# A change to a kernel

A Trainium2 kernel in raw Bass. Each change is traced through the code before it is run; then its result is given, and at the end why.

## The inputs

From the reference program:

~~~python
kernel_name = 'mk_adaln_ffn_d1_seqx_r4_d0a503'
~~~

The reference program's inputs, by name, type and shape:

~~~text
x: float32 [32, 64, 1024]
cond_128: float32 [32, 128]
L0_cond_W0: float32 [128, 128]
L0_cond_b0: float32 [128]
L0_cond_W1: float32 [128, 128]
L0_cond_b1: float32 [128]
L0_cond_W2: float32 [128, 8]
L0_cond_b2: float32 [8]
L0_cond_weight: float32 [8, 64, 64, 1]
L0_cond_bias_k: float32 [8, 64]
L0_ffn_up: float32 [16, 64, 256]
L0_ffn_down: float32 [16, 256, 64]
L0_ffn_perm: int32 [1024]
~~~

## The kernel

This version passes the check below.

~~~python
import concourse.bass as bass
from concourse import mybir
from contextlib import ExitStack
B, CH, D = 32, 64, 1024
H, DH, M = 16, 64, 256
E_IN, HID, K = 128, 128, 8
P = 128
TOK = B * CH
TW = 512
QT = TOK // TW
CHUNKS = D // P
TILES = CHUNKS * QT
PAIRS = TW // P
HEADS = P // DH
MC = M // P
RING = 2 * QT
LAG = 2
OB = CH // 16
ROWS = D * QT
C_EMB = 0
C_W0 = C_EMB + B
C_W1 = C_W0 + HID
C_W2 = C_W1 + HID
C_B0 = C_W2 + K
C_B1 = C_B0 + 1
C_B2 = C_B1 + 1
C_ID = C_B2 + K
C_SEL = C_ID + P
C_COND = C_SEL + 16
C_BK = C_COND
C_WK = C_BK + OB
C_ALL = C_WK + OB * P
def adaln_ffn(nc, xt, perm, packed, up_l, down_l, out):
    f32, f32r, i32 = mybir.dt.float32, mybir.dt.float32r, mybir.dt.int32
    ALU, ACT, AX = mybir.AluOpType, mybir.ActivationFunctionType, mybir.AxisListType
    ctx = ExitStack()
    with ctx:
        def sb(name, shape, dt=f32):
            return ctx.enter_context(nc.sbuf_tensor(name, shape, dt))
        def sem(name):
            return ctx.enter_context(nc.semaphore(name))
        cond = sb("cond", [P, C_ALL])
        h1 = sb("h1", [P, B])
        h2 = sb("h2", [P, B])
        logits = sb("logits", [B, K])
        top = sb("top", [B, 1])
        neg_top = sb("neg_top", [B, 1])
        expd = sb("expd", [B, K])
        total = sb("total", [B, 1])
        inv_total = sb("inv_total", [B, 1])
        att_rep = sb("att_rep", [B, K, 16])
        att_sel = sb("att_sel", [P, B, 16])
        bias_lhs = sb("bias_lhs", [P, OB, P])
        mix_w = sb("mix_w", [P, B // 2, 2, CH])
        mix_b = sb("mix_b", [P, B, CH])
        perm_sb = sb("perm_sb", [P, CHUNKS], i32)
        idx_all = sb("idx_all", [P, CHUNKS, QT], i32)
        idx = sb("idx", [P, RING], i32)
        g = sb("g", [P, RING, TW])
        xp = sb("xp", [P, 2, TW])
        t = sb("t", [P, 2, TW])
        ts = sb("ts", [P, 2, HEADS, TW], f32r)
        hid = sb("hid", [P, 2, MC, HEADS, TW])
        up_raw = sb("up_raw", [P, 2, HEADS, M])
        up_hi = sb("up_hi", [P, 2, HEADS, M], f32r)
        up_lo = sb("up_lo", [P, 2, HEADS, M], f32r)
        dn = sb("dn", [P, 2, HEADS, MC, DH])
        ps = ctx.enter_context(nc.psum_tensor("ps", [P, 8, TW], f32))
        HB, XB, TB, YB = 0, 4, 5, 6
        s_perm, s_cond, s_experts = sem("s_perm"), sem("s_cond"), sem("s_experts")
        s_idx_all, s_idx, s_passed = sem("s_idx_all"), sem("s_idx"), sem("s_passed")
        s_zero = sem("s_zero")
        s_cmm, s_cact, s_cdve = sem("s_cmm"), sem("s_cact"), sem("s_cdve")
        s_aggw, s_aggb, s_mixw, s_mixb = sem("s_aggw"), sem("s_aggb"), sem("s_mixw"), sem("s_mixb")
        s_gathered = [sem(f"s_gathered{r}") for r in range(RING)]
        s_scattered = [sem(f"s_scattered{r}") for r in range(RING)]
        s_up = [sem(f"s_up{r}") for r in range(2)]
        s_dn = [sem(f"s_dn{r}") for r in range(2)]
        s_up_hi, s_up_split = sem("s_up_hi"), sem("s_up_split")
        s_trans, s_xp = sem("s_trans"), sem("s_xp")
        s_mix, s_t = sem("s_mix"), sem("s_t")
        s_hi, s_lo = sem("s_hi"), sem("s_lo")
        s_upped, s_gelu = sem("s_upped"), sem("s_gelu")
        s_down, s_final = sem("s_down"), sem("s_final")
        def steps(eng, step):
            for r in range(-3, 0):
                step(0, r)
            with eng.Fori(0, TILES - 2 * RING + 1, RING) as base:
                for r in range(RING):
                    step(base, r)
            for r in range(RING):
                step(TILES - RING, r)
        def exists(base, r):
            return not isinstance(base, int) or 0 <= base + r < TILES
        block = ctx.enter_context(nc.Block())
        @block.sync
        def _(sp):
            sp.dma_start(perm_sb[:, :], perm).then_inc(s_perm, 16)
            sp.dma_start(cond[:, 0:C_COND], packed[:, 0:C_COND]).then_inc(s_cond, 16)
            def load(up_row, down_row, r):
                for half in range(2):
                    sp.dma_start(up_raw[half * DH:(half + 1) * DH, r, :, :].rearrange("p e m -> p (e m)"),
                                 up_l[bass.ds(up_row, DH), :]).then_inc(s_up[r], 16)
                sp.dma_start(dn[:, r, :, :, :].rearrange("p e c d -> p (e c d)"),
                             down_l[bass.ds(down_row, P), :]).then_inc(s_dn[r], 16)
            sp.dma_start(cond[:, C_COND:C_ALL], packed[:, C_COND:C_ALL]).then_inc(s_experts, 16)
            for r in range(2):
                load(r * DH, r * P, r)
            with sp.Fori(2, CHUNKS - 1, 2) as chunk:
                for r in range(2):
                    sp.wait_ge(s_down, (chunk + (r - 1)) * QT)
                    load((chunk + r) * DH, (chunk + r) * P, r)
        @block.gpsimd
        def _(pool):
            nc.gpsimd.memset(mix_w[:, :, :, :], 0.0).then_inc(s_zero, 1)
            pool.wait_ge(s_idx_all, QT)
            nc.gpsimd.tensor_copy(idx[:, :], idx_all[:, 0:2, :].rearrange("p c q -> p (c q)")).then_inc(s_idx, 1)
            pool.wait_ge(s_idx, 1)
            def gather(r):
                pool.indirect_dma_start(out=g[:, r, :], out_offset=None, in_=xt,
                                        in_offset=bass.IndirectOffsetOnAxis(ap=idx[:, r:r + 1], axis=0),
                                        ).then_inc(s_gathered[r], 16)
            def split(base, c):
                r = c % 2
                pool.wait_ge(s_up[r], (base + c - r) * 16 + 32)
                if not isinstance(base, int) or base + c >= 2:
                    pool.wait_ge(s_upped, (base + (c - 1)) * QT * MC)
                    pool.sem_inc(s_passed, 1)
                nc.gpsimd.tensor_copy(up_hi[:, r, :, :], up_raw[:, r, :, :]).then_inc(s_up_hi, 1)
                pool.wait_ge(s_up_hi, base + c + 1)
                nc.gpsimd.tensor_tensor(up_lo[:, r, :, :], up_raw[:, r, :, :], up_hi[:, r, :, :].bitcast(f32),
                                        ALU.subtract).then_inc(s_up_split, 1)
            for r in range(RING):
                gather(r)
            split(0, 0)
            split(0, 1)
            def scatter(base, r):
                slot = r % RING
                pool.wait_ge(s_final, base + r + 1)
                pool.sem_inc(s_passed, 1)
                pool.indirect_dma_start(out=out,
                                        out_offset=bass.IndirectOffsetOnAxis(ap=idx[:, slot:slot + 1], axis=0),
                                        in_=g[:, slot, :], in_offset=None).then_inc(s_scattered[slot], 16)
            def refill(base, r):
                pool.wait_ge(s_scattered[r], base * (16 // RING) + 16)
                nc.gpsimd.tensor_copy(idx[:, r:r + 1], idx_flat[:, bass.ds(base + (RING + r), 1)]).then_inc(s_idx, 1)
                pool.wait_ge(s_idx, base + (r + 2))
                pool.sem_inc(s_passed, 1)
                gather(r)
            idx_flat = idx_all[:, :, :].rearrange("p c q -> p (c q)")
            for r in range(LAG):
                scatter(0, r)
            with pool.Fori(0, TILES - 2 * RING + 1, RING) as base:
                for r in range(RING):
                    scatter(base, r + LAG)
                    refill(base, r)
                    if r % QT == 1:
                        split(base // QT, 2 + r // QT)
            for r in range(LAG, RING):
                scatter(TILES - RING, r)
            for r in range(RING):
                pool.wait_ge(s_scattered[r], (TILES // RING) * 16)
        @block.scalar
        def _(act):
            b0, b1 = cond[:, C_B0:C_B0 + 1], cond[:, C_B1:C_B1 + 1]
            act.wait_ge(s_cmm, 1)
            nc.scalar.activation(h1[:, :], ps[:, YB, 0:B], ACT.Gelu, bias=b0).then_inc(s_cact, 1)
            act.wait_ge(s_cmm, 2)
            nc.scalar.activation(h2[:, :], ps[:, YB, 64:64 + B], ACT.Gelu, bias=b1).then_inc(s_cact, 1)
            act.wait_ge(s_cdve, 2)
            nc.scalar.activation(expd[:, :], logits[:, :], ACT.Exp, bias=neg_top[:, :],
                                 accum_out=total[:, :]).then_inc(s_cact, 1)
            act.wait_ge(s_zero, 1)
            act.wait_ge(s_aggw, 1)
            nc.scalar.activation(mix_w[DH:P, :, 1, :].rearrange("p a (n o) -> p n a o", n=OB),
                                 ps[DH:P, 0:OB, :].rearrange("p n (a h o) -> p n a h o", h=2, o=16)[:, :, :, 1, :],
                                 ACT.Copy).then_inc(s_mixw, 1)
            act.wait_ge(s_aggb, 1)
            nc.scalar.activation(mix_b[:, :, CH // 2:CH].rearrange("p b (n o) -> p n b o", o=16),
                                 ps[:, OB // 2:OB, :].rearrange("p n (b o) -> p n b o", o=16),
                                 ACT.Copy).then_inc(s_mixb, 1)
            def hi(base, r, e):
                if not exists(base, r):
                    return
                act.wait_ge(s_t, base + r + 1)
                if not isinstance(base, int) or base + r >= 2:
                    act.wait_ge(s_upped, (base + (r - 1)) * MC)
                rows = slice(e * DH, (e + 1) * DH)
                nc.scalar.activation(ts[rows, r % 2, e, :], t[rows, r % 2, :], ACT.Copy).then_inc(s_hi, 1)
            def gelu(base, r, c):
                if not exists(base, r):
                    return
                act.wait_ge(s_upped, (base + r) * MC + c + 1)
                if not isinstance(base, int) or base + r >= 2:
                    act.wait_ge(s_down, (base + (r - 1)))
                nc.scalar.activation(hid[:, r % 2, c, :, :], ps[:, HB + 2 * c:HB + 2 * c + 2, :],
                                     ACT.Gelu).then_inc(s_gelu, 1)
            def step(base, r):
                hi(base, r + 2, 1)
                gelu(base, r + 1, 1)
                hi(base, r + 3, 0)
                gelu(base, r + 2, 0)
            steps(act, step)
        @block.vector
        def _(dve):
            dve.wait_ge(s_perm, 16)
            for q in range(QT):
                nc.vector.tensor_scalar(idx_all[:, :, q], perm_sb[:, :], QT, q, ALU.mult, ALU.add).then_inc(s_idx_all, 1)
            dve.wait_ge(s_cmm, 3)
            nc.vector.tensor_tensor(logits[:, :], ps[0:B, YB, 128:128 + K], cond[0:B, C_B2:C_B2 + K],
                                    ALU.add).then_inc(s_cdve, 1)
            dve.wait_ge(s_cdve, 1)
            nc.vector.tensor_reduce(neg_top[:, :], logits[:, :], AX.X, ALU.max, negate=True).then_inc(s_cdve, 1)
            dve.wait_ge(s_cact, 3)
            nc.vector.reciprocal(inv_total[:, :], total[:, :]).then_inc(s_cdve, 1)
            dve.wait_ge(s_cdve, 3)
            nc.vector.tensor_scalar(att_rep[:, :, :], expd[:, :].rearrange("p (k a) -> p k a", a=1).broadcast_to((B, K, 16)),
                                    inv_total[:, :], None, ALU.mult).then_inc(s_cdve, 1)
            dve.wait_ge(s_experts, 16)
            nc.vector.tensor_copy(bias_lhs[:, :, :],
                                  cond[:, C_BK:C_BK + OB].rearrange("p (n a) -> p n a", a=1).broadcast_to((P, OB, P))).then_inc(s_cdve, 1)
            dve.wait_ge(s_cmm, 4)
            nc.vector.tensor_tensor(att_sel[:, :, :],
                                    ps[:, YB, 192:192 + B].rearrange("p (b a) -> p b a", a=1).broadcast_to((P, B, 16)),
                                    cond[:, C_SEL:C_SEL + 16].rearrange("p (a o) -> p a o", a=1).broadcast_to((P, B, 16)),
                                    ALU.mult).then_inc(s_cdve, 1)
            dve.wait_ge(s_zero, 1)
            dve.wait_ge(s_aggw, 1)
            nc.vector.tensor_copy(mix_w[0:DH, :, 0, :].rearrange("p a (n o) -> p n a o", n=OB),
                                  ps[0:DH, 0:OB, :].rearrange("p n (a h o) -> p n a h o", h=2, o=16)[:, :, :, 0, :]
                                  ).then_inc(s_mixw, 1)
            dve.wait_ge(s_aggb, 1)
            nc.vector.tensor_copy(mix_b[:, :, 0:CH // 2].rearrange("p b (n o) -> p n b o", o=16),
                                  ps[:, 0:OB // 2, :].rearrange("p n (b o) -> p n b o", o=16)
                                  ).then_inc(s_mixb, 1)
            def take_xp(base, r):
                if not exists(base, r):
                    return
                dve.wait_ge(s_trans, base + r + 1)
                if not isinstance(base, int) or base + r >= 2:
                    dve.wait_ge(s_mix, base + (r - 1))
                nc.vector.tensor_copy(xp[:, r % 2, :], ps[:, XB, :]).then_inc(s_xp, 1)
            def take_t(base, r):
                if not exists(base, r):
                    return
                q = r % QT
                if isinstance(base, int) and base + r == 0:
                    dve.wait_ge(s_mixb, 2)
                dve.wait_ge(s_mix, base + r + 1)
                if not isinstance(base, int) or base + r >= 2:
                    dve.wait_ge(s_hi, (base + (r - 1)) * HEADS)
                bq = B // QT
                nc.vector.tensor_tensor(t[:, r % 2, :], ps[:, TB, :],
                                        mix_b[:, q * bq:(q + 1) * bq, :].rearrange("p b o -> p (b o)"),
                                        ALU.add).then_inc(s_t, 1)
            def lo(base, r, e):
                if not exists(base, r):
                    return
                dve.wait_ge(s_hi, (base + r) * HEADS + e + 1)
                rows = slice(e * DH, (e + 1) * DH)
                other = slice((1 - e) * DH, (2 - e) * DH)
                nc.vector.tensor_tensor(ts[other, r % 2, e, :], t[rows, r % 2, :], ts[rows, r % 2, e, :].bitcast(f32),
                                        ALU.subtract).then_inc(s_lo, 1)
            def final(base, r):
                if not exists(base, r):
                    return
                dve.wait_ge(s_down, base + r + 1)
                nc.vector.tensor_tensor(g[:, r % RING, :], ps[:, YB + r % 2, :], g[:, r % RING, :],
                                        ALU.add).then_inc(s_final, 1)
            def step(base, r):
                final(base, r)
                take_xp(base, r + 3)
                lo(base, r + 2, 1)
                take_t(base, r + 3)
                lo(base, r + 3, 0)
            steps(dve, step)
        @block.tensor
        def _(pe):
            ident = cond[:, C_ID:C_ID + P]
            pe.wait_ge(s_cond, 16)
            nc.tensor.matmul(ps[:, YB, 0:B], cond[:, C_W0:C_W0 + HID], cond[:, C_EMB:C_EMB + B],
                             start=True, stop=True).then_inc(s_cmm, 1)
            pe.wait_ge(s_cact, 1)
            nc.tensor.matmul(ps[:, YB, 64:64 + B], cond[:, C_W1:C_W1 + HID], h1[:, :],
                             start=True, stop=True).then_inc(s_cmm, 1)
            pe.wait_ge(s_cact, 2)
            nc.tensor.matmul(ps[0:B, YB, 128:128 + K], h2[:, :], cond[:, C_W2:C_W2 + K],
                             start=True, stop=True).then_inc(s_cmm, 1)
            pe.wait_ge(s_cdve, 4)
            nc.tensor.matmul(ps[:, YB, 192:192 + B], att_rep[:, :, :].rearrange("p k a -> p (k a)"),
                             cond[0:B, C_ID:C_ID + B], start=True, stop=True).then_inc(s_cmm, 1)
            pe.wait_ge(s_experts, 16)
            pe.wait_ge(s_cdve, 6)
            rhs = att_sel[:, :, :].rearrange("p b o -> p (b o)")
            for n in range(OB):
                last = nc.tensor.matmul(ps[:, n, :], cond[:, C_WK + n * P:C_WK + (n + 1) * P], rhs,
                                        start=True, stop=True)
            last.then_inc(s_aggw, 1)
            pe.wait_ge(s_mixw, 2)
            for n in range(OB):
                last = nc.tensor.matmul(ps[:, n, :], bias_lhs[:, n, :], rhs, start=True, stop=True)
            last.then_inc(s_aggb, 1)
            def trans(base, r):
                if not exists(base, r):
                    return
                slot = r % RING
                pe.wait_ge(s_gathered[slot], (base + (r - slot)) * (16 // RING) + 16)
                if not isinstance(base, int) or base + r >= 1:
                    pe.wait_ge(s_xp, base + r)
                for a in range(PAIRS):
                    last = nc.tensor.transpose(ps[:, XB, a * P:(a + 1) * P], g[:, slot, a * P:(a + 1) * P], ident)
                last.then_inc(s_trans, 1)
            def mix(base, r):
                if not exists(base, r):
                    return
                pe.wait_ge(s_xp, base + r + 1)
                if not isinstance(base, int) or base + r >= 1:
                    pe.wait_ge(s_t, base + r)
                for a in range(PAIRS):
                    pair = (r % QT) * PAIRS + a
                    last = nc.tensor.matmul(ps[:, TB, a * P:(a + 1) * P], xp[:, r % 2, a * P:(a + 1) * P],
                                            mix_w[:, pair, :, :].rearrange("p h o -> p (h o)"),
                                            start=True, stop=True)
                last.then_inc(s_mix, 1)
            def up(base, r, c):
                if not exists(base, r):
                    return
                w = (r % RING) // QT
                if c == 0:
                    pe.wait_ge(s_lo, (base + r + 1) * HEADS)
                    if r % QT == 0:
                        pe.wait_ge(s_up_split, (base // QT) + (r // QT + 1))
                if not isinstance(base, int) or base + r >= 1:
                    pe.wait_ge(s_gelu, (base + (r - 1)) * MC + c + 1)
                for e in range(HEADS):
                    for n, wt in enumerate((up_hi, up_lo)):
                        last = nc.tensor.matmul(ps[:, HB + 2 * c + e, :], wt[:, w, e, c * P:(c + 1) * P],
                                                ts[:, r % 2, e, :], start=(n == 0), stop=(n == 1))
                last.then_inc(s_upped, 1)
            def down(base, r, c):
                if not exists(base, r):
                    return
                slot = r % RING
                w = slot // QT
                if c == 0:
                    if r % QT == 0:
                        pe.wait_ge(s_dn[w], (base + (r - slot)) * (16 // RING) + 16)
                    if not isinstance(base, int) or base + r >= 2:
                        pe.wait_ge(s_final, base + (r - 1))
                pe.wait_ge(s_gelu, (base + r) * MC + c + 1)
                for e in range(HEADS):
                    last = nc.tensor.matmul(ps[e * DH:(e + 1) * DH, YB + r % 2, :], dn[:, w, e, c, :],
                                            hid[:, r % 2, c, e, :], start=(c == 0), stop=(c == MC - 1))
                if c == MC - 1:
                    last.then_inc(s_down, 1)
            def step(base, r):
                down(base, r, 1)
                trans(base, r + 3)
                up(base, r + 1, 1)
                down(base, r + 1, 0)
                if exists(base, r + 3) and isinstance(base, int) and base + r + 3 == 0:
                    pe.wait_ge(s_mixw, 2)
                mix(base, r + 3)
                if exists(base, r + 2) and isinstance(base, int) and base + r + 2 == 0:
                    pe.wait_ge(s_mixb, 2)
                up(base, r + 2, 0)
            steps(pe, step)
def kernel(**inputs):
    import numpy as np
    import concourse.bacc as bacc
    from concourse import mybir as mb
    from concourse.bass_utils import run_bass_kernel_spmd
    a = {name: np.asarray(v) for name, v in inputs.items()}
    xt = np.ascontiguousarray(a["x"].reshape(TOK, D).T).reshape(ROWS, TW)
    perm = np.ascontiguousarray(a["L0_ffn_perm"].reshape(CHUNKS, P).T)
    bcast = lambda v: np.broadcast_to(v, (P,) + v.shape)
    experts = a["L0_cond_weight"].reshape(K, OB, 16, CH).transpose(0, 2, 1, 3).reshape(P, OB, 1, CH)
    bias_k = a["L0_cond_bias_k"].reshape(K, OB, 16).transpose(0, 2, 1).reshape(P, OB)
    packed = np.concatenate([
        a["cond_128"].T, a["L0_cond_W0"], a["L0_cond_W1"], a["L0_cond_W2"],
        a["L0_cond_b0"].reshape(P, 1), a["L0_cond_b1"].reshape(P, 1), bcast(a["L0_cond_b2"]),
        np.eye(P, dtype=np.float32), np.tile(np.eye(16, dtype=np.float32), (K, 1)),
        bias_k, np.broadcast_to(experts, (P, OB, 2, CH)).reshape(P, OB * P),
    ], axis=1)
    up_l = np.ascontiguousarray(a["L0_ffn_up"].reshape(CHUNKS, HEADS, DH, M).transpose(0, 2, 1, 3)).reshape(CHUNKS * DH, HEADS * M)
    down_l = np.ascontiguousarray(a["L0_ffn_down"].reshape(CHUNKS, HEADS, MC, P, DH).transpose(0, 3, 1, 2, 4)).reshape(CHUNKS * P, HEADS * MC * DH)
    nc = bacc.Bacc("TRN2", target_bir_lowering=False, num_devices=1)
    arrays, args = {}, []
    for name, v in (("xt", xt), ("perm", perm), ("packed", packed), ("up_l", up_l), ("down_l", down_l)):
        arrays[name] = v
        args.append(nc.dram_tensor(name, v.shape, mb.dt.from_np(v.dtype), kind="ExternalInput").ap())
    out = nc.dram_tensor("out", (ROWS, TW), mb.dt.float32, kind="ExternalOutput").ap()
    adaln_ffn(nc, *args, out)
    r = run_bass_kernel_spmd(nc, [arrays], core_ids=[0])
    got = r.results[0]["out"]
    return np.ascontiguousarray(got.reshape(D, TOK).T).reshape(B, CH, D)
~~~

## The check

Each version is built for the chip and then run in the instruction-level simulator with its race detector on. The run must end, and the outputs must be finite and agree with the reference within bounds. A version can fail by a data race, a semaphore race, a deadlock, NaN or inf, wrong values, a read of memory that it has not written, or a refusal by the build. The simulator fills memory that was never written with NaN and refuses most reads of bytes that still belong to an earlier tile.

## Change 1, to the kernel above

~~~diff
--- before.py
+++ after.py
@@ -10,7 +10,8 @@
 QT = TOK // TW
 CHUNKS = D // P
 TILES = CHUNKS * QT
-PAIRS = TW // P
+BQ = B // QT
+PAIRS = BQ // 2
 HEADS = P // DH
 MC = M // P
 RING = 2 * QT
@@ -46,6 +47,7 @@
         top = sb("top", [B, 1])
         neg_top = sb("neg_top", [B, 1])
         expd = sb("expd", [B, K])
+        warm = sb("warm", [1, 1])
         total = sb("total", [B, 1])
         inv_total = sb("inv_total", [B, 1])
         att_rep = sb("att_rep", [B, K, 16])
@@ -71,6 +73,7 @@
         s_idx_all, s_idx, s_passed = sem("s_idx_all"), sem("s_idx"), sem("s_passed")
         s_zero = sem("s_zero")
         s_cmm, s_cact, s_cdve = sem("s_cmm"), sem("s_cact"), sem("s_cdve")
+        s_sel = sem("s_sel")
         s_aggw, s_aggb, s_mixw, s_mixb = sem("s_aggw"), sem("s_aggb"), sem("s_mixw"), sem("s_mixb")
         s_gathered = [sem(f"s_gathered{r}") for r in range(RING)]
         s_scattered = [sem(f"s_scattered{r}") for r in range(RING)]
@@ -83,15 +86,19 @@
         s_upped, s_gelu = sem("s_upped"), sem("s_gelu")
         s_down, s_final = sem("s_down"), sem("s_final")
         def steps(eng, step):
-            for r in range(-3, 0):
+            for r in range(-2, 3):
                 step(0, r)
             with eng.Fori(0, TILES - 2 * RING + 1, RING) as base:
-                for r in range(RING):
+                for r in range(3, RING + 3):
                     step(base, r)
-            for r in range(RING):
+            for r in range(3, RING + 1):
                 step(TILES - RING, r)
         def exists(base, r):
             return not isinstance(base, int) or 0 <= base + r < TILES
+        def first(base, r):
+            return r if isinstance(base, int) and base == 0 else None
+        agg_w = ps[:, YB, :].rearrange("p (n a h o) -> p n a h o", n=OB, h=2, o=16)
+        agg_b = ps[:, YB + 1, :].rearrange("p (n b o) -> p n b o", n=OB, o=16)
         block = ctx.enter_context(nc.Block())
         @block.sync
         def _(sp):
@@ -132,7 +139,8 @@
                                         ALU.subtract).then_inc(s_up_split, 1)
             for r in range(RING):
                 gather(r)
-            split(0, 0)
+                if r == 3:
+                    split(0, 0)
             split(0, 1)
             def scatter(base, r):
                 slot = r % RING
@@ -154,7 +162,7 @@
                 for r in range(RING):
                     scatter(base, r + LAG)
                     refill(base, r)
-                    if r % QT == 1:
+                    if r % QT == 2:
                         split(base // QT, 2 + r // QT)
             for r in range(LAG, RING):
                 scatter(TILES - RING, r)
@@ -164,21 +172,22 @@
         def _(act):
             b0, b1 = cond[:, C_B0:C_B0 + 1], cond[:, C_B1:C_B1 + 1]
             act.wait_ge(s_cmm, 1)
-            nc.scalar.activation(h1[:, :], ps[:, YB, 0:B], ACT.Gelu, bias=b0).then_inc(s_cact, 1)
+            nc.scalar.activation(h1[:, :], ps[:, HB, 0:B], ACT.Gelu, bias=b0).then_inc(s_cact, 1)
             act.wait_ge(s_cmm, 2)
-            nc.scalar.activation(h2[:, :], ps[:, YB, 64:64 + B], ACT.Gelu, bias=b1).then_inc(s_cact, 1)
+            nc.scalar.activation(h2[:, :], ps[:, HB, 64:64 + B], ACT.Gelu, bias=b1).then_inc(s_cact, 1)
             act.wait_ge(s_cdve, 2)
             nc.scalar.activation(expd[:, :], logits[:, :], ACT.Exp, bias=neg_top[:, :],
                                  accum_out=total[:, :]).then_inc(s_cact, 1)
-            act.wait_ge(s_zero, 1)
-            act.wait_ge(s_aggw, 1)
-            nc.scalar.activation(mix_w[DH:P, :, 1, :].rearrange("p a (n o) -> p n a o", n=OB),
-                                 ps[DH:P, 0:OB, :].rearrange("p n (a h o) -> p n a h o", h=2, o=16)[:, :, :, 1, :],
-                                 ACT.Copy).then_inc(s_mixw, 1)
-            act.wait_ge(s_aggb, 1)
-            nc.scalar.activation(mix_b[:, :, CH // 2:CH].rearrange("p b (n o) -> p n b o", o=16),
-                                 ps[:, OB // 2:OB, :].rearrange("p n (b o) -> p n b o", o=16),
-                                 ACT.Copy).then_inc(s_mixb, 1)
+            nc.scalar.activation(warm[:, :], warm[:, :], ACT.Gelu)
+            def take_mix(q):
+                if q == 0:
+                    act.wait_ge(s_zero, 1)
+                act.wait_ge(s_aggw, q + 1)
+                nc.scalar.activation(mix_w[DH:P, q * PAIRS:(q + 1) * PAIRS, 1, :].rearrange("p a (n o) -> p n a o", n=OB),
+                                     agg_w[DH:P, :, :, 1, :], ACT.Copy).then_inc(s_mixw, 1)
+                act.wait_ge(s_aggb, q + 1)
+                nc.scalar.activation(mix_b[:, q * BQ:(q + 1) * BQ, :].rearrange("p b (n o) -> p n b o", n=OB),
+                                     agg_b, ACT.Copy).then_inc(s_mixb, 1)
             def hi(base, r, e):
                 if not exists(base, r):
                     return
@@ -196,10 +205,14 @@
                 nc.scalar.activation(hid[:, r % 2, c, :, :], ps[:, HB + 2 * c:HB + 2 * c + 2, :],
                                      ACT.Gelu).then_inc(s_gelu, 1)
             def step(base, r):
-                hi(base, r + 2, 1)
-                gelu(base, r + 1, 1)
-                hi(base, r + 3, 0)
-                gelu(base, r + 2, 0)
+                if first(base, r) in (-1, 0, 1):
+                    take_mix(r + 1)
+                hi(base, r + 1, 0)
+                hi(base, r + 1, 1)
+                gelu(base, r, 0)
+                gelu(base, r, 1)
+                if first(base, r) == 1:
+                    take_mix(3)
             steps(act, step)
         @block.vector
         def _(dve):
@@ -207,7 +220,7 @@
             for q in range(QT):
                 nc.vector.tensor_scalar(idx_all[:, :, q], perm_sb[:, :], QT, q, ALU.mult, ALU.add).then_inc(s_idx_all, 1)
             dve.wait_ge(s_cmm, 3)
-            nc.vector.tensor_tensor(logits[:, :], ps[0:B, YB, 128:128 + K], cond[0:B, C_B2:C_B2 + K],
+            nc.vector.tensor_tensor(logits[:, :], ps[0:B, HB, 128:128 + K], cond[0:B, C_B2:C_B2 + K],
                                     ALU.add).then_inc(s_cdve, 1)
             dve.wait_ge(s_cdve, 1)
             nc.vector.tensor_reduce(neg_top[:, :], logits[:, :], AX.X, ALU.max, negate=True).then_inc(s_cdve, 1)
@@ -220,19 +233,17 @@
             nc.vector.tensor_copy(bias_lhs[:, :, :],
                                   cond[:, C_BK:C_BK + OB].rearrange("p (n a) -> p n a", a=1).broadcast_to((P, OB, P))).then_inc(s_cdve, 1)
             dve.wait_ge(s_cmm, 4)
-            nc.vector.tensor_tensor(att_sel[:, :, :],
-                                    ps[:, YB, 192:192 + B].rearrange("p (b a) -> p b a", a=1).broadcast_to((P, B, 16)),
-                                    cond[:, C_SEL:C_SEL + 16].rearrange("p (a o) -> p a o", a=1).broadcast_to((P, B, 16)),
-                                    ALU.mult).then_inc(s_cdve, 1)
-            dve.wait_ge(s_zero, 1)
-            dve.wait_ge(s_aggw, 1)
-            nc.vector.tensor_copy(mix_w[0:DH, :, 0, :].rearrange("p a (n o) -> p n a o", n=OB),
-                                  ps[0:DH, 0:OB, :].rearrange("p n (a h o) -> p n a h o", h=2, o=16)[:, :, :, 0, :]
-                                  ).then_inc(s_mixw, 1)
-            dve.wait_ge(s_aggb, 1)
-            nc.vector.tensor_copy(mix_b[:, :, 0:CH // 2].rearrange("p b (n o) -> p n b o", o=16),
-                                  ps[:, 0:OB // 2, :].rearrange("p n (b o) -> p n b o", o=16)
-                                  ).then_inc(s_mixb, 1)
+            def select(q):
+                nc.vector.tensor_tensor(att_sel[:, q * BQ:(q + 1) * BQ, :],
+                                        ps[:, HB, 192 + q * BQ:192 + (q + 1) * BQ].rearrange("p (b a) -> p b a", a=1).broadcast_to((P, BQ, 16)),
+                                        cond[:, C_SEL:C_SEL + 16].rearrange("p (a o) -> p a o", a=1).broadcast_to((P, BQ, 16)),
+                                        ALU.mult).then_inc(s_sel, 1)
+            def take_mix(q):
+                if q == 0:
+                    dve.wait_ge(s_zero, 1)
+                dve.wait_ge(s_aggw, q + 1)
+                nc.vector.tensor_copy(mix_w[0:DH, q * PAIRS:(q + 1) * PAIRS, 0, :].rearrange("p a (n o) -> p n a o", n=OB),
+                                      agg_w[0:DH, :, :, 0, :]).then_inc(s_mixw, 1)
             def take_xp(base, r):
                 if not exists(base, r):
                     return
@@ -244,14 +255,13 @@
                 if not exists(base, r):
                     return
                 q = r % QT
-                if isinstance(base, int) and base + r == 0:
-                    dve.wait_ge(s_mixb, 2)
+                if isinstance(base, int) and base + r < QT:
+                    dve.wait_ge(s_mixb, r + 1)
                 dve.wait_ge(s_mix, base + r + 1)
                 if not isinstance(base, int) or base + r >= 2:
                     dve.wait_ge(s_hi, (base + (r - 1)) * HEADS)
-                bq = B // QT
                 nc.vector.tensor_tensor(t[:, r % 2, :], ps[:, TB, :],
-                                        mix_b[:, q * bq:(q + 1) * bq, :].rearrange("p b o -> p (b o)"),
+                                        mix_b[:, q * BQ:(q + 1) * BQ, :].rearrange("p b o -> p (b o)"),
                                         ALU.add).then_inc(s_t, 1)
             def lo(base, r, e):
                 if not exists(base, r):
@@ -268,38 +278,57 @@
                 nc.vector.tensor_tensor(g[:, r % RING, :], ps[:, YB + r % 2, :], g[:, r % RING, :],
                                         ALU.add).then_inc(s_final, 1)
             def step(base, r):
-                final(base, r)
-                take_xp(base, r + 3)
-                lo(base, r + 2, 1)
-                take_t(base, r + 3)
-                lo(base, r + 3, 0)
+                if first(base, r) == -2:
+                    select(0)
+                if first(base, r) in (-1, 0, 1):
+                    take_mix(r + 1)
+                take_t(base, r + 1)
+                if first(base, r) in (-2, -1):
+                    take_xp(base, r + 2)
+                lo(base, r + 1, 0)
+                lo(base, r + 1, 1)
+                if first(base, r) not in (-2, -1):
+                    take_xp(base, r + 2)
+                if first(base, r) == -2:
+                    for q in range(1, QT):
+                        select(q)
+                if first(base, r) == 1:
+                    take_mix(3)
+                final(base, r - 1)
             steps(dve, step)
         @block.tensor
         def _(pe):
             ident = cond[:, C_ID:C_ID + P]
             pe.wait_ge(s_cond, 16)
-            nc.tensor.matmul(ps[:, YB, 0:B], cond[:, C_W0:C_W0 + HID], cond[:, C_EMB:C_EMB + B],
+            nc.tensor.matmul(ps[:, HB, 0:B], cond[:, C_W0:C_W0 + HID], cond[:, C_EMB:C_EMB + B],
                              start=True, stop=True).then_inc(s_cmm, 1)
             pe.wait_ge(s_cact, 1)
-            nc.tensor.matmul(ps[:, YB, 64:64 + B], cond[:, C_W1:C_W1 + HID], h1[:, :],
+            nc.tensor.matmul(ps[:, HB, 64:64 + B], cond[:, C_W1:C_W1 + HID], h1[:, :],
                              start=True, stop=True).then_inc(s_cmm, 1)
             pe.wait_ge(s_cact, 2)
-            nc.tensor.matmul(ps[0:B, YB, 128:128 + K], h2[:, :], cond[:, C_W2:C_W2 + K],
+            nc.tensor.matmul(ps[0:B, HB, 128:128 + K], h2[:, :], cond[:, C_W2:C_W2 + K],
                              start=True, stop=True).then_inc(s_cmm, 1)
             pe.wait_ge(s_cdve, 4)
-            nc.tensor.matmul(ps[:, YB, 192:192 + B], att_rep[:, :, :].rearrange("p k a -> p (k a)"),
+            nc.tensor.matmul(ps[:, HB, 192:192 + B], att_rep[:, :, :].rearrange("p k a -> p (k a)"),
                              cond[0:B, C_ID:C_ID + B], start=True, stop=True).then_inc(s_cmm, 1)
-            pe.wait_ge(s_experts, 16)
-            pe.wait_ge(s_cdve, 6)
-            rhs = att_sel[:, :, :].rearrange("p b o -> p (b o)")
-            for n in range(OB):
-                last = nc.tensor.matmul(ps[:, n, :], cond[:, C_WK + n * P:C_WK + (n + 1) * P], rhs,
-                                        start=True, stop=True)
-            last.then_inc(s_aggw, 1)
-            pe.wait_ge(s_mixw, 2)
-            for n in range(OB):
-                last = nc.tensor.matmul(ps[:, n, :], bias_lhs[:, n, :], rhs, start=True, stop=True)
-            last.then_inc(s_aggb, 1)
+            def aggregate(q):
+                if q == 0:
+                    pe.wait_ge(s_experts, 16)
+                    pe.wait_ge(s_cdve, 5)
+                pe.wait_ge(s_sel, q + 1)
+                rhs = att_sel[:, q * BQ:(q + 1) * BQ, :].rearrange("p b o -> p (b o)")
+                if q > 0:
+                    pe.wait_ge(s_mixw, 2 * q)
+                for n in range(OB):
+                    last = nc.tensor.matmul(ps[:, YB, n * P:(n + 1) * P], cond[:, C_WK + n * P:C_WK + (n + 1) * P],
+                                            rhs, start=True, stop=True)
+                last.then_inc(s_aggw, 1)
+                if q > 0:
+                    pe.wait_ge(s_mixb, q)
+                for n in range(OB):
+                    last = nc.tensor.matmul(ps[:, YB + 1, n * P:(n + 1) * P], bias_lhs[:, n, :], rhs,
+                                            start=True, stop=True)
+                last.then_inc(s_aggb, 1)
             def trans(base, r):
                 if not exists(base, r):
                     return
@@ -314,6 +343,8 @@
                 if not exists(base, r):
                     return
                 pe.wait_ge(s_xp, base + r + 1)
+                if isinstance(base, int) and base + r < QT:
+                    pe.wait_ge(s_mixw, 2 * (r + 1))
                 if not isinstance(base, int) or base + r >= 1:
                     pe.wait_ge(s_t, base + r)
                 for a in range(PAIRS):
@@ -347,6 +378,9 @@
                         pe.wait_ge(s_dn[w], (base + (r - slot)) * (16 // RING) + 16)
                     if not isinstance(base, int) or base + r >= 2:
                         pe.wait_ge(s_final, base + (r - 1))
+                    elif base + r == 0:
+                        pe.wait_ge(s_mixw, 2 * QT)
+                        pe.wait_ge(s_mixb, QT)
                 pe.wait_ge(s_gelu, (base + r) * MC + c + 1)
                 for e in range(HEADS):
                     last = nc.tensor.matmul(ps[e * DH:(e + 1) * DH, YB + r % 2, :], dn[:, w, e, c, :],
@@ -354,16 +388,16 @@
                 if c == MC - 1:
                     last.then_inc(s_down, 1)
             def step(base, r):
-                down(base, r, 1)
-                trans(base, r + 3)
-                up(base, r + 1, 1)
-                down(base, r + 1, 0)
-                if exists(base, r + 3) and isinstance(base, int) and base + r + 3 == 0:
-                    pe.wait_ge(s_mixw, 2)
-                mix(base, r + 3)
-                if exists(base, r + 2) and isinstance(base, int) and base + r + 2 == 0:
-                    pe.wait_ge(s_mixb, 2)
-                up(base, r + 2, 0)
+                if first(base, r) in (-1, 0, 1):
+                    aggregate(r + 1)
+                mix(base, r + 1)
+                up(base, r, 0)
+                up(base, r, 1)
+                trans(base, r + 2)
+                if first(base, r) == 1:
+                    aggregate(3)
+                down(base, r - 1, 0)
+                down(base, r - 1, 1)
             steps(pe, step)
 def kernel(**inputs):
     import numpy as np
~~~

### Trace

1. The diff, hunk by hunk.
- `BQ = B // QT` = 8, `PAIRS = BQ // 2` = 4, the same value as `TW // P`.
- New SBUF tensor `warm` [1, 1]; new semaphore `s_sel`.
- `steps`: prologue r = -2..2, loop r = 3..10, tail r = 3..8 at base 24; new `first`; views `agg_w` (bank 6) and `agg_b` (bank 7).
- Pool: `split(0, 0)` moves behind gather 3; loop splits move to `r % QT == 2`.
- ScalarE: conditioning reads move to bank HB = 0; new Gelu on `warm`; `take_mix(q)` per quarter; new step order.
- VectorE: logits read from bank 0; `select(q)`, `take_mix(q)`; `take_t` waits `s_mixb >= r + 1`; new step order.
- TensorE: conditioning matmuls into bank 0; `aggregate(q)` into banks 6 and 7; new waits in `mix` and `down`; new step order.

2. Constants and coverage. QT = 4, TILES = 32, RING = 8, OB = 4. The loop runs base = 0, 8, 16. Absolute steps are -2..2, then 3..26, then 27..32. `mix(r + 1)` covers tiles 0..31, `up(r)` 0..31, `trans(r + 2)` 0..31, `down(r - 1)` and `final(r - 1)` reach tile 31 at step 32. In the loop base is a multiple of 8, so `r % 2`, `r % QT` and `r % RING` still name the right slot for r up to 12. For `trans` at base 0, step 10: r = 12, slot 4, wait (0 + 8)·2 + 16 = 32, the second gather of slot 4, which is tile 12. For `up` at r = 8: `s_up_split >= 0 + 3`, chunk 2, w = 0. For `down` at r = 8: `s_dn[0] >= 32`, the second load. These counts are consistent.

3. Who writes `warm` before its first read? The name occurs twice in the changed version: the allocation `warm = sb("warm", [1, 1])` and `nc.scalar.activation(warm[:, :], warm[:, :], ACT.Gelu)`. The activation has `warm` as both input and output, so its read comes before its own write. The only memset is `nc.gpsimd.memset(mix_w[:, :, :, :], 0.0)`, which covers another tensor. The DMAs write `perm_sb`, `cond`, `up_raw`, `dn`, `g` and `out`. Nothing writes the four bytes of `warm`. The activation therefore reads SBUF that the kernel never wrote, which the simulator holds as NaN. No instruction reads `warm` later, so the value cannot reach `out`; the fault is the read itself, which the check lists as a failure.

4. Is that line reached on every schedule? It stands on the ScalarE queue directly behind the Exp. The chain up to there: `s_cond >= 16`, matmul 1, Gelu into `h1` (`s_cmm >= 1`), matmul 2 (`s_cact >= 1`), Gelu into `h2`, matmul 3 (`s_cact >= 2`), logits add (`s_cmm >= 3`), reduce (`s_cdve >= 1`), Exp (`s_cdve >= 2`). Each wait is met by its predecessor, and the `warm` line has no wait of its own. It runs before any tile is mixed.

5. Does anything fail before it? The bank 0 accesses form the serial chain of step 4, so no two engines touch bank 0 together. `trans` of tile 0 in step -2 is queued behind matmul 4, which waits `s_cdve >= 4`, itself after the Exp. On Pool, `split(0, 0)` waits `s_up[0] >= 32` for both halves, then `s_up_hi >= 1` before the subtract; it touches `up_raw`, `up_hi`, `up_lo` only. As to the build: each aggregate matmul writes 128 fp32 columns inside one bank, with rhs of 8·16 = 128 columns; `agg_w` splits 512 as 4·4·2·16 and `agg_b` as 4·8·16, matching the `mix_w` and `mix_b` slices. A one-partition fp32 SBUF operand is aligned and within ScalarE's ports.

6. `s_cdve` and `s_sel`. With the old att_sel increment gone, `s_cdve` ends at 5 after the `bias_lhs` copy, and `aggregate(0)` waits for 5. `select(0)` follows `dve.wait_ge(s_cmm, 4)`. Can `up(0, 0)` overwrite bank 0 while selects 1..3 read it? It waits `s_lo >= 2`, raised in VectorE step -1, queued after the selects of step -2; `aggregate(1)` before it has waited only `s_sel >= 2`. The order rests on the `s_lo` increments, which come after waits on `s_hi` far downstream; this place is less direct than a wait on `s_sel`, and it lies later than step 3.

7. Banks 6 and 7. `s_mixw` gets one increment from each engine per quarter. Can `s_mixw >= 2q` be met by two increments of one engine? The q-th `take_mix` of either engine waits `s_aggw >= q + 1`, which follows TensorE's wait for 2q, so both earlier copies are in. For `mix` of tile 2, the wait is 6 and `aggregate(3)` is queued after it, so only quarters 0..2 can count. VectorE reads partitions 0..63 and ScalarE 64..127 of bank 6; the Trainium skill, page "PSUM — Partial Sum Buffer", states that different quadrants of one bank may be accessed at once. `down` of tile 0 (step 1, after `aggregate(3)`) waits `s_mixw >= 8` and `s_mixb >= 4`, which also cover tile 1 writing bank 7.

8. Deadlock in the prologue? TensorE step 1: aggregate(2), mix(2), up(1), trans(3), aggregate(3), down(0). `aggregate(3)` needs `s_mixw >= 6` and `s_mixb >= 3`, given at the head of step 1 on both engines. ScalarE's `take_mix(3)` follows gelu(1), which needs up(1) only. VectorE's `take_mix(3)` follows `take_xp(3)`, which needs trans(3), and precedes final(0). Every producer is queued ahead of its consumer.

9. Ring and splits. refill of tile r + 8 follows scatter of tile r + 2, needing final(r + 2), run in step r + 3; trans(r + 8) comes in step r + 6. Split of chunk 2 comes at r = 2 after scatter 4, hence final(4) in step 5; it waits `s_upped >= 8` and the load gated by `s_down >= 4`; up(8) needs it in step 8. Chunk 7 is split at base 16, r = 6, after final(24), ahead of up(28). No cycle forms.

10. Weighing. The read of unwritten `warm` is certain on every schedule and comes in the conditioning prologue, ahead of all pipeline work. The later waits close, the bank 0 reuse of step 6 being the least direct. A NaN report is a lesser possibility, as is a run that lets the read pass. The forecast is a failure by a read of memory that was never written.

Verdict before the run: it reads memory that it has not written, or goes out of bounds (chance of passing: 10 in 100).

### Result

The version read memory that it had not written, or went out of bounds.

~~~text
RuntimeError: Attempt to read data for sbuf tensor warm (id: 13) accessed memory that's uninitialized
~~~

## Trying a fix

Step 3 found it: the message's sbuf tensor `warm` (id 13) is read by the added Gelu, which is its only writer. A repair can give that Gelu a written input; ScalarE can already read `cond` there, as `b0` does, so neither a memset nor a wait is needed.

~~~diff
--- before.py
+++ after.py
@@ -179,5 +179,5 @@
             nc.scalar.activation(expd[:, :], logits[:, :], ACT.Exp, bias=neg_top[:, :],
                                  accum_out=total[:, :]).then_inc(s_cact, 1)
-            nc.scalar.activation(warm[:, :], warm[:, :], ACT.Gelu)
+            nc.scalar.activation(warm[:, :], b0[0:1, :], ACT.Gelu)
             def take_mix(q):
                 if q == 0:
~~~

The Gelu now reads one element of the first bias, loaded before `s_cond` reaches 16; ScalarE is ordered behind that through `s_cmm`, and `warm` is only written. No count or space total changes. The remaining risk is a fault hidden later: the bank 0 reuse ordered through `s_lo`, or the shared banks 6 and 7. Their waits appear to close, so a pass is likely. Chance of passing: 86 in 100.

The patched version passed the check.

The run confirms that the added Gelu's input was the fault and that no later one stops the check; the patched version was not run on a chip. The patch cures it: the input is loaded data, already ordered, and `warm` is only written. It adds no wait and keeps the extra Gelu. The change's other hunks passed together, none tested alone.

## Why change 1 failed

The deciding rule is the check's own: SBUF bytes must be written before an instruction such as this Gelu reads them, even when the result is unused. Before the change no instruction used such a scratch tensor, and each input of the ScalarE prologue was written before a wait let it be read.

The added line is likely meant to bring the Gelu table back early: the Trainium skill, page "ScalarE: Activation LUTs", puts exp and gelu in different table sets.

By the code, only the checker objects: stale bytes there cannot reach `out` (not run on a chip).

The trace in hindsight. Step 3 decided it, by asking who writes the scratch tensor before its first read; step 4 showed that the line is always reached.

Step 6 holds one false phrase: "`aggregate(1)` before it has waited only `s_sel >= 2`". It also waits `s_mixw >= 2` and `s_mixb >= 1`, and VectorE's share of that `s_mixw` count comes from `take_mix(0)`, queued behind selects 1..3. So the order does not rest on the `s_lo` increments alone.

Step 10's phrase "ahead of all pipeline work" is false as well. Pool's gathers and first splits wait on nothing from ScalarE, and `trans` of tile 0 is ordered behind the Exp but not behind the `warm` line.

The message settles step 10's doubts: the read is refused, and it is not reported as NaN. The patched version keeps the bank 0 reuse unchanged, so the pass closes that doubt in the simulator, as the `s_mixw` wait does by the code; it was not run on a chip.

To carry over. When a change adds an instruction that reads on-chip memory, even one whose result nobody uses, check who writes its input bytes before it runs. An in-place instruction on a freshly allocated tensor reads unwritten memory.
